# A change to a kernel

A Trainium2 kernel in raw Bass. Each change is traced through the code before it is run; then its result is given, and at the end why.

## The inputs

From the reference program:

~~~python
kernel_name = 'mk_hybrid_d1_jaxref_r8_1bf10c'
~~~

The reference program's inputs, by name, type and shape:

~~~text
L0_attn_a_x: float32 [4, 1024, 128]
L0_attn_a_W_kv: float32 [128, 32]
L0_attn_a_g_kv: float32 [32]
L0_attn_a_W_kdec: float32 [32, 128]
L0_attn_a_W_vdec: float32 [32, 128]
L0_attn_a_W_q: float32 [128, 64]
L0_attn_a_W_qdec: float32 [64, 128]
L0_attn_a_W_krope: float32 [128, 512]
L0_attn_a_W_qrope: float32 [64, 512]
L0_attn_a_W_o: float32 [128, 128]
L0_attn_b_time_decay: float32 [128]
L0_attn_b_time_first: float32 [128]
L0_attn_b_time_mix: float32 [128]
L0_attn_b_Wk: float32 [128, 128]
L0_attn_b_Wv: float32 [128, 128]
L0_attn_b_Wr: float32 [128, 128]
L0_attn_b_Wo: float32 [128, 128]
L0_ffn_W1: float32 [512, 128]
L0_ffn_b1: float32 [512]
L0_ffn_W2: float32 [128, 512]
L0_ffn_b2: float32 [128]
~~~

## The kernel

This version passes the check below. Parts that the changes do not touch are left out, as marked.

~~~python
import numpy as np
import concourse.bass as bass
from concourse import mybir
from contextlib import ExitStack
F32 = mybir.dt.float32
F32R = mybir.dt.float32r
BF16 = mybir.dt.bfloat16
ALU = mybir.AluOpType
ACT = mybir.ActivationFunctionType
AX = mybir.AxisListType
P = 128
B, T, C = 4, 1024, 128
NB = T // P
H = 512
NHEAD, HD, ROPE = 16, 8, 32
QR, KVR = 64, 32
G, HG = 4, 4
SCALE = float(1.0 / np.sqrt(np.float32(HD + ROPE)))
RMS_EPS, LN_EPS = 1e-6, 1e-5
NTERM = 3 * (HD + ROPE)
MROW = NTERM
VW = 32
PRING = 8
STEPS = [(1, j) for j in range(NB)] + [(0, j) for j in range(NB // 2)]
NSTEP = len(STEPS)
PIECES = ([(h, i, 1) for h in range(HG) for i in range(NB // 2, NB)]
          + [(h, i, 0) for h in range(HG) for i in range(NB)])
NEED_FIRST_HALF = HG * NB // 2
NPIECE = len(PIECES)
PER_STEP = 5
UNITS = [("q", 1), ("k", 1), ("q", 0), ("k", 0)]
UNIT_STEP = {1: 0, 2: 1, 3: 2, 4: 3}
HI_STEP = {4: 0, 6: 1, 8: 2, 11: 3}
NDMA = 12
def pieces_at(t):
    return PIECES[PER_STEP * t:PER_STEP * (t + 1)]
def misc_uses(g, last):
    at = {t: [] for t in range(NSTEP)}
    rope_on = not (last and g >= 2)
    if rope_on:
        for t, u in UNIT_STEP.items():
            at[t].append(("rope", u))
    if g > 0:
        at[2].append(("turn", 0))
    at[10].append(("turn", 1))
    if g == 1 and not last:
        at[5].append(("xT", 0))
        at[6].append(("xT", 1))
        at[7].append(("kv", 0))
        at[8].append(("qT", 0))
        at[9].append(("qT", 1))
        at[11] += [("kvT", 0), ("kvT", 1)]
    if g == 2 and not last:
        at[5] += [("qc", 0), ("qc", 1)]
        at[6] += [("kc", 0), ("kc", 1)]
        at[7].append(("v", 0))
        at[8].append(("v", 1))
    if not (last and g == 3):
        at[11].append(("max", 0))
    return at
class Count:
    def __init__(self, keys, start, per, b):
        self.at = {}
        n = list(start)
        for use, key in enumerate(keys):
            bank = use % 2
            n[bank] += 1
            self.at[key] = (bank, b * per[bank] + n[bank])
        self.end = tuple(n)
    def __call__(self, *key):
        return self.at[key]
def bass_attention_block(nc, x, W_kv, g_kv, W_kdec, W_vdec, W_q, W_qdec, W_krope, W_qrope, W_o, tables, x1):
    with ExitStack() as ctx:
        def sb(name, shape, dt=F32):
            return ctx.enter_context(nc.sbuf_tensor(name, shape, dt))
        def sem(name):
            return ctx.enter_context(nc.semaphore(name))
        table = sb("table", [P, 2 * T])
        squares = sb("squares", [P, 3, P])
        cos, sin, ident = table[:, 0:T], table[:, T:2 * T], squares[:, 0, :]
# ... lines 81 to 99 left out
        qT = sb("qT", [QR, T])
# ... lines 101 to 105 left out
        kvT = sb("kvT", [KVR, T])
# ... lines 107 to 113 left out
        raw = sb("raw", [P, 2, T])
        swp = sb("swp", [P, 2, T])
# ... lines 116 to 125 left out
        def bank(name):
            return ctx.enter_context(nc.psum_tensor(name, [P, H], F32))
# ... lines 128 to 137 left out
        rstd_ready = sem("rstd_ready")
# ... lines 139 to 142 left out
        misc_read = [sem(f"misc_read{i}") for i in range(2)]
        rope_mul = sem("rope_mul")
        rope_rounded = sem("rope_rounded")
        rope_split = sem("rope_split")
# ... lines 147 to 160 left out
        x1_rows = x1.rearrange("b (i p) c -> p (b i) c", p=P)
        def lin(b, per, c):
            return b * per + c
        def after(b, g, per, k):
            return b * (G * per) + (g * per + k + 1)
        def nxt(b, g, by):
            return (b + 1, g + by - G) if g + by >= G else (b, g + by)
        def first(b, g=0):
            return isinstance(b, int) and b == 0 and g == 0
        prep_keys = [("xT", 0), ("xT", 1), ("kv", 0), ("qT", 0), ("qT", 1), ("kvT", 0), ("kvT", 1),
# ... lines 171 to 174 left out
        def body_keys(last):
            keys = [(*k, g) for g in range(G) for ks_ in misc_uses(g, last).values() for k in ks_]
            return keys + [("turn_end", 0, 0), ("hT", 0, 0), ("hT", 1, 0), ("wo", 0, 0), ("wo", 1, 0)]
        n_body = len(body_keys(False))
        def body_count(b, last):
            return Count(body_keys(last), prologue.end, ((n_body + 1) // 2, n_body // 2), b)
        def full(eng, use):
            eng.wait_ge(misc_full[use[0]], use[1])
            return misc[use[0]]
        def read(eng, use):
            eng.wait_ge(misc_read[use[0]], use[1])
        block = ctx.enter_context(nc.Block())
        @block.tensor
        def _(pe):
            def take(use):
                bank, n = use
                if not (isinstance(n, int) and n == 1):
                    pe.wait_ge(misc_read[bank], n - 1)
                return misc[bank]
            def give(ins, use):
                ins.then_inc(misc_full[use[0]], 1)
            def prep(bn, name, k, use, count, g):
                ps = take(use)
                cols = slice(k * H, (k + 1) * H)
                if name == "xT":
                    pe.wait_ge(ln_step, lin(bn, 4, 4))
                    for i in range(4):
                        ins = nc.tensor.transpose(ps[:, i * P:(i + 1) * P], xn[:, 4 * k + i, :], ident)
                elif name == "kv":
                    read(pe, count("xT", 0, g))
                    read(pe, count("xT", 1, g))
                    for i in range(NB):
                        ins = nc.tensor.matmul(ps[:, i * KVR:(i + 1) * KVR], xT[:, i * P:(i + 1) * P], w_kv[:],
                                               start=True, stop=True)
                elif name == "qT":
                    ins = nc.tensor.matmul(ps[0:QR, :], w_q[:], xT[:, cols], start=True, stop=True)
                elif name == "kvT":
                    pe.wait_ge(kv_step, lin(bn, 4, 4))
                    for i in range(4):
                        ins = nc.tensor.transpose(ps[0:KVR, i * P:(i + 1) * P], kvn[:, 4 * k + i, :], ident)
                elif name == "qc":
                    ins = nc.tensor.matmul(ps[:, :], w_qdec[:], qT[:, cols], start=True, stop=True)
                elif name == "kc":
                    ins = nc.tensor.matmul(ps[:, :], w_kdec[:], kvT[:, cols], start=True, stop=True)
                elif name == "v":
                    for i in range(4):
                        at = (4 * k + i) * P
                        ins = nc.tensor.matmul(ps[:, i * P:(i + 1) * P], kvT[:, at:at + P], w_vdec[:],
                                               start=True, stop=True)
                give(ins, use)
            def rope_unit(gg, u, use):
                name, k = UNITS[u]
                ps = take(use)
                w, src = (w_qrope, qT) if name == "q" else (w_krope, xT)
                give(nc.tensor.matmul(ps[:, :], w[:, gg, :], src[:, k * H:(k + 1) * H], start=True, stop=True), use)
            def piece(b, g, n):
                h, i, kh = PIECES[n]
                q, k = qs[g % 2], ks[g % 2]
                if n == 0:
                    pe.wait_ge(half_in[1], after(b, g, 16 * NDMA, 16 * NDMA - 1))
                if n == NEED_FIRST_HALF:
                    pe.wait_ge(half_in[0], after(b, g, 16 * NDMA, 16 * NDMA - 1))
                if not (first(b, g) and n < 2):
                    pe.wait_ge(max_done, after(b, g, NPIECE, n - 2))
                end = min(P * (i + 1), H * (kh + 1))
                width = end - kh * H
                wide = max(width, 2 * P)
                diagonal = end == P * (i + 1)
                ps = a_ps[n % 2]
                ins = nc.tensor.matmul(ps[:, 0:wide], q[0:NTERM, h, i * P:(i + 1) * P],
                                       k[0:NTERM, h, kh * H:kh * H + wide], start=True, stop=not diagonal)
                if diagonal:
                    ins = nc.tensor.matmul(ps[:, width - P:width], ident_b[:], future_keys[:],
                                           start=False, stop=True)
                ins.then_inc(a_full, 1)
            def turn_max(b, g, use):
                ps = take(use)
                pe.wait_ge(max_joined, after(b, g, 1, 0))
                give(nc.tensor.transpose(ps[0:HG * NB, 0:P], mx[:, 0, :, :].rearrange("p h i -> p (h i)"), ident), use)
            def scores(b, g, t, h):
                c, j = STEPS[t]
                n = 4 * t + h
                q, k = qs[g % 2], ks[g % 2]
                if n == 0:
                    pe.wait_ge(m_in, after(b, g, 32, 31))
                if not (g == 0 and n < 2):
                    pe.wait_ge(probs_ready, after(b, g, 4 * NSTEP, n - 2))
                q0 = max(c * H, j * P)
                wide0 = min(q0, (c + 1) * H - 2 * P)
                diagonal = j * P >= c * H
                ps = b_ps[n % 2]
                ins = nc.tensor.matmul(ps[:, wide0 - c * H:H], k[0:MROW + 2, h, j * P:(j + 1) * P],
                                       q[0:MROW + 2, h, wide0:(c + 1) * H], start=True, stop=not diagonal)
                if diagonal:
                    d0 = q0 - c * H
                    ins = nc.tensor.matmul(ps[:, d0:d0 + P], ident_b[:], future_rows[:], start=False, stop=True)
                ins.then_inc(b_full, 1)
            def values(b, g, t):
                c, j = STEPS[t]
                lo = max(c * H, j * P) - c * H
                if j == 0 and g > 0:
                    pe.wait_ge(acc_out, lin(b, 2 * G, 2 * g - c))
                if t == 0:
                    pe.wait_ge(v_set, lin(b, 1, 1))
                pe.wait_ge(probs_ready, after(b, g, 4 * NSTEP, 4 * t + 3))
                last_j = NB - 1 if c == 1 else NB // 2 - 1
                for h in range(HG):
                    ins = nc.tensor.matmul(acc[c][32 * h:32 * h + VW, lo:H], v_now[:, j, HG * g + h, :],
                                           probs[:, (4 * t + h) % PRING, lo:H], start=(j == 0), stop=(j == last_j))
                ins.then_inc(pv_done, 1)
            def turn_half(b, g, c, use):
                ps = take(use)
                pe.wait_ge(acc_out, lin(b, 2 * G, 2 * g + 2 - c))
                for i in range(4):
                    ins = nc.tensor.transpose(ps[:, i * P:(i + 1) * P], oT[:, c, i * P:(i + 1) * P], ident)
                give(ins, use)
            def stage(b, g, last, count):
                more = not (last and g == G - 1)
                ba, ga = nxt(b, g, 1)
                br, gr = nxt(b, g, 2)
                for t in range(NSTEP):
                    todo = list(range(NPIECE))[PER_STEP * t:PER_STEP * (t + 1)] if more else []
                    while t == 0 and todo:
                        piece(ba, ga, todo.pop(0))
                    if t == 0 and g > 0:
                        values(b, g - 1, NSTEP - 1)
                    for h in range(HG):
                        scores(b, g, t, h)
                        if todo:
                            piece(ba, ga, todo.pop(0))
                    for n in todo:
                        piece(ba, ga, n)
                    if t > 0:
                        values(b, g, t - 1)
                    for name, k in misc_uses(g, last)[t]:
                        use = count(name, k, g)
                        if name == "rope":
                            if (gr, k) == (0, 0):
                                read(pe, count("qT", 0, 1))
                                read(pe, count("qT", 1, 1))
                            rope_unit(gr, k, use)
                        elif name == "turn":
                            turn_half(b, g - 1 + k, k, use)
                        elif name == "max":
                            turn_max(ba, ga, use)
                        else:
                            if name == "qc" and k == 0:
                                read(pe, count("kvT", 0, 1))
                                read(pe, count("kvT", 1, 1))
                            prep(b + 1, name, k, use, count, g)
            def body(b, last):
                count = body_count(b, last)
                for g in range(G):
                    stage(b, g, last, count)
                values(b, G - 1, NSTEP - 1)
                turn_half(b, G - 1, 0, count("turn_end", 0, 0))
                for k in range(2):
                    use = count("hT", k, 0)
                    ps = take(use)
                    read(pe, count("turn_end", 0, 0))
                    for i in range(4):
                        ins = nc.tensor.transpose(ps[:, i * P:(i + 1) * P], heads[:, 4 * k + i, :], ident)
                    give(ins, use)
                for k in range(2):
                    use = count("wo", k, 0)
                    ps = take(use)
                    read(pe, count("hT", k, 0))
                    for i in range(4):
                        at = (4 * k + i) * P
                        ins = nc.tensor.matmul(ps[:, i * P:(i + 1) * P], headsT[:, at:at + P], w_o[:],
                                               start=True, stop=True)
                    give(ins, use)
# ... lines 347 to 364 left out
        def _(act):
            def prep(bn, name, k, use):
                cols = slice(k * H, (k + 1) * H)
                if name not in ("xT", "qT", "kvT", "qc", "kc", "v"):
                    return
                if name == "v" and k == 0 and not first(bn):
                    act.wait_ge(v_set, lin(bn, 1, 0))
                if name == "qc" and k == 0 and not first(bn):
                    for i in range(2):
                        act.wait_ge(half_in[i], lin(bn, 16 * NDMA * G, 0))
                ps = full(act, use)
                free = misc_read[use[0]]
                if name == "xT":
                    nc.scalar.activation(xT[:, cols], ps[:, :], ACT.Copy).then_inc(free, 1)
                elif name == "qT":
                    nc.scalar.activation(qT[:, cols], ps[0:QR, :], ACT.Copy).then_inc(free, 1)
                elif name == "kvT":
                    nc.scalar.activation(kvT[:, cols], ps[0:KVR, :], ACT.Copy, scale=g_col[:, 0:1]).then_inc(free, 1)
                elif name == "v":
                    nc.scalar.activation(v_next[:, 4 * k:4 * k + 4, :].rearrange("p i c -> p (i c)"), ps[:, :],
                                         ACT.Copy).then_inc(free, 1)
                else:
                    x_ = 0 if name == "qc" else 1
                    nc.scalar.activation(cont_hi[:, x_, cols], ps[:, :], ACT.Copy).then_inc(cont_rounded, 1)
            def rope_rows(b, g, u, use):
                name, k = UNITS[u]
                x_ = 0 if name == "q" else 1
                cols = slice(k * H, (k + 1) * H)
                ps = full(act, use)
                if not first(b, g):
                    act.wait_ge(rope_split, after(b, g, 4, u - 4))
                nc.scalar.activation(raw[:, x_, cols], ps[:, :], ACT.Copy)
                nc.scalar.activation(swp[0:64, x_, cols], ps[64:128, :], ACT.Copy)
                nc.scalar.activation(swp[64:128, x_, cols], ps[0:64, :], ACT.Copy).then_inc(misc_read[use[0]], 1)
            def exponential(b, g, t, h):
                c, j = STEPS[t]
                n = 4 * t + h
                lo = max(c * H, j * P) - c * H
                act.wait_ge(b_full, after(b, g, 4 * NSTEP, n))
                if h == 0 and not (g == 0 and t < 2):
                    act.wait_ge(pv_done, after(b, g, NSTEP, t - 2))
                nc.scalar.activation(probs[:, n % PRING, lo:H], b_ps[n % 2][:, lo:H], ACT.Exp,
                                     scale=SCALE).then_inc(probs_ready, 1)
            def copies(b, g, t, last, count):
                br, gr = nxt(b, g, 2)
                for name, k in misc_uses(g, last)[t]:
                    if name == "rope":
                        rope_rows(br, gr, k, count(name, k, g))
                    else:
                        prep(b + 1, name, k, count(name, k, g))
            def body(b, last):
                count = body_count(b, last)
                for g in range(G):
                    for t in range(NSTEP):
                        exponential(b, g, t, 0)
                        exponential(b, g, t, 1)
                        if t > 0:
                            copies(b, g, t - 1, last, count)
                        exponential(b, g, t, 2)
                        exponential(b, g, t, 3)
                    copies(b, g, NSTEP - 1, last, count)
                for k in range(2):
                    use = count("hT", k, 0)
                    ps = full(act, use)
                    nc.scalar.activation(headsT[:, k * H:(k + 1) * H], ps[:, :], ACT.Copy).then_inc(misc_read[use[0]], 1)
            act.wait_ge(consts_in, 16 * NCONST)
            act.wait_ge(minus_rows_in, 16 * 2 * HG)
# ... lines 432 to 440 left out
        def _(dve):
            def ln_stats(bn):
                dve.wait_ge(x_in, lin(bn, 16, 16))
                for i in range(NB):
                    ins = nc.vector.bn_stats(stats[:, i, :], xn[:, i, :])
                ins.then_inc(ln_step, 1)
                dve.wait_ge(ln_step, lin(bn, 4, 1))
                for i in range(NB):
                    ins = nc.vector.bn_aggr(mv[:, i, :], stats[:, i, :])
                ins.then_inc(ln_step, 1)
                dve.wait_ge(ln_step, lin(bn, 4, 2))
                nc.vector.tensor_scalar(var_eps[:], mv[:, :, 1], LN_EPS, None, ALU.add).then_inc(ln_step, 1)
            def ln_apply(bn):
                dve.wait_ge(rstd_ready, lin(bn, 2, 1))
                for i in range(NB):
                    ins = nc.vector.tensor_scalar(xn[:, i, :], xn[:, i, :], mv[:, i, 0:1], rstd[:, i:i + 1],
                                                  ALU.subtract, ALU.mult)
                ins.then_inc(ln_step, 1)
            def kv_squares(bn, use):
                ps = full(dve, use)
                nc.vector.tensor_copy(kvn[:].rearrange("p i r -> p (i r)"), ps[:, 0:NB * KVR]).then_inc(misc_read[use[0]], 1)
                read(dve, use)
                nc.vector.tensor_tensor(kvsq[:], kvn[:], kvn[:], ALU.mult).then_inc(kv_step, 1)
                dve.wait_ge(kv_step, lin(bn, 4, 1))
                nc.vector.tensor_reduce(kvss[:], kvsq[:], AX.X, ALU.add).then_inc(kv_step, 1)
                dve.wait_ge(kv_step, lin(bn, 4, 2))
                nc.vector.tensor_scalar(kvms[:], kvss[:], 1.0 / KVR, RMS_EPS, ALU.mult, ALU.add).then_inc(kv_step, 1)
            def kv_apply(bn):
                dve.wait_ge(rstd_ready, lin(bn, 2, 2))
                for i in range(NB):
                    ins = nc.vector.tensor_scalar(kvn[:, i, :], kvn[:, i, :], kvr[:, i:i + 1], None, ALU.mult)
                ins.then_inc(kv_step, 1)
            def content_low(bn, name, k, use):
                x_ = 0 if name == "qc" else 1
                cols = slice(k * H, (k + 1) * H)
                dve.wait_ge(cont_rounded, lin(bn, 4, 2 * x_ + k + 1))
                ps = misc[use[0]]
                nc.vector.tensor_tensor(cont_lo[:, x_, cols], ps[:, :], cont_hi[:, x_, cols].bitcast(F32),
                                        ALU.subtract).then_inc(misc_read[use[0]], 1)
            def set_v(bn, use):
                read(dve, use)
                nc.vector.tensor_copy(v_now[:, :, :, 0:HD], v_next[:].rearrange("p i (h d) -> p i h d", d=HD)).then_inc(v_set, 1)
            def rope_round(b, g, u):
                name, k = UNITS[u]
                x_ = 0 if name == "q" else 1
                cols = slice(k * H, (k + 1) * H)
                dve.wait_ge(rope_mul, after(b, g, 12, 3 * u + 2))
                if not first(b, g):
                    dve.wait_ge(half_in[k], after(b, g, 16 * NDMA, -1))
                nc.vector.tensor_copy(rope_hi[:, x_, cols], raw[:, x_, cols]).then_inc(rope_rounded, 1)
            def maximum(b, g, n):
                h, i, kh = PIECES[n]
                width = min(P * (i + 1), H * (kh + 1)) - kh * H
                dve.wait_ge(a_full, after(b, g, NPIECE, n))
                if n == 0 and not first(b, g):
                    dve.wait_ge(max_joined, after(b, g, 1, -1))
                nc.vector.tensor_reduce(mx[:, kh, h, i:i + 1], a_ps[n % 2][:, 0:width], AX.X, ALU.max).then_inc(max_done, 1)
            def join_max(b, g):
                dve.wait_ge(max_done, after(b, g, NPIECE, NPIECE - 1))
                half = NB // 2
                nc.vector.tensor_tensor(mx[:, 0, :, half:NB], mx[:, 0, :, half:NB], mx[:, 1, :, half:NB],
                                        ALU.max).then_inc(max_joined, 1)
            def split_max(b, g, use):
                ps = full(dve, use)
                if not first(b, g):
                    dve.wait_ge(m_in, after(b, g, 32, -1))
                nc.vector.tensor_copy(m_hi[:], ps[0:HG * NB, 0:P]).then_inc(max_rounded, 1)
                dve.wait_ge(max_rounded, after(b, g, 1, 0))
                nc.vector.tensor_tensor(m_lo[:], ps[0:HG * NB, 0:P], m_hi[:].bitcast(F32),
                                        ALU.subtract).then_inc(misc_read[use[0]], 1)
            def copy_acc(b, g, c):
                dve.wait_ge(pv_done, after(b, g, NSTEP, NB - 1 if c == 1 else NSTEP - 1))
                nc.vector.tensor_copy(oT[:, c, :], acc[c][:, :]).then_inc(acc_out, 1)
            def normalise(b, g, c, use):
                ps = full(dve, use)[:, :].rearrange("p (i h v) -> p i h v", i=4, v=VW)
                nc.vector.reciprocal(rsum[:, c, :, :], ps[:, :, :, HD]).then_inc(rsum_ready, 1)
                dve.wait_ge(rsum_ready, lin(b, 2 * G, 2 * g + 2 - c))
                w = HG * HD
                dst = heads[:, 4 * c:4 * c + 4, g * w:(g + 1) * w].rearrange("p i (h d) -> p i h d", d=HD)
                nc.vector.tensor_tensor(dst, ps[:, :, :, 0:HD],
                                        rsum[:, c, :, :].unsqueeze(3).broadcast_to([P, 4, HG, HD]),
                                        ALU.mult).then_inc(misc_read[use[0]], 1)
            def body(b, last):
                count = body_count(b, last)
                for g in range(G):
                    more = not (last and g == G - 1)
                    ba, ga = nxt(b, g, 1)
                    br, gr = nxt(b, g, 2)
                    for t in range(NSTEP):
                        if more:
                            for n in list(range(NPIECE))[PER_STEP * t:PER_STEP * (t + 1)]:
                                maximum(ba, ga, n)
                        if t == 1 and g > 0:
                            copy_acc(b, g - 1, 0)
                        if t == 3 and g > 0:
                            normalise(b, g - 1, 0, count("turn", 0, g))
                        if t == 9:
                            copy_acc(b, g, 1)
                            if more:
                                join_max(ba, ga)
                        if t == 11:
                            normalise(b, g, 1, count("turn", 1, g))
                        if t in HI_STEP and not (last and g >= 2):
                            rope_round(br, gr, HI_STEP[t])
                        if not last and (g, t) == (0, 3):
                            ln_stats(b + 1)
                        if not last and (g, t) == (1, 0):
                            ln_apply(b + 1)
                        if not last and (g, t) == (1, 8):
                            kv_squares(b + 1, count("kv", 0, 1))
                        if not last and (g, t) == (1, 10):
                            kv_apply(b + 1)
                        if not last and g == 2 and t in (6, 7):
                            for k in range(2):
                                name = "qc" if t == 6 else "kc"
                                content_low(b + 1, name, k, count(name, k, 2))
                    if more:
                        split_max(ba, ga, count("max", 0, g))
                copy_acc(b, G - 1, 0)
                normalise(b, G - 1, 0, count("turn_end", 0, 0))
                if not last:
                    set_v(b + 1, count("v", 1, 2))
                for k in range(2):
                    use = count("wo", k, 0)
                    ps = full(dve, use)
                    if k == 0:
                        dve.wait_ge(xres_in, lin(b, 16, 16))
                    rows = xres[:, 4 * k:4 * k + 4, :].rearrange("p i c -> p (i c)")
                    nc.vector.tensor_tensor(rows, ps[:, :], rows, ALU.add).then_inc(misc_read[use[0]], 1)
            nc.vector.memset(headsT[0:2, :], -1.0).then_inc(setup_done, 1)
            dve.wait_ge(consts_in, 16 * NCONST)
            nc.vector.tensor_copy(ident_b[:], squares[:, 0, :]).then_inc(setup_done, 1)
# ... lines 573 to 597 left out
                maximum(0, 0, n)
            join_max(0, 0)
            split_max(0, 0, prologue("max", 0, 0))
            for b in range(B - 1):
                body(b, False)
            body(B - 1, True)
        @block.gpsimd
        def _(pool):
            def power(bn, which):
                if which == 0:
                    pool.wait_ge(ln_step, lin(bn, 4, 3))
                    nc.gpsimd.tensor_tensor(rstd[:], var_eps[:], half_neg[:], ALU.pow).then_inc(rstd_ready, 1)
                else:
                    pool.wait_ge(kv_step, lin(bn, 4, 3))
                    nc.gpsimd.tensor_tensor(kvr[:], kvms[:], half_neg[:], ALU.pow).then_inc(rstd_ready, 1)
            def rope(b, g, u, use):
                name, k = UNITS[u]
                x_ = 0 if name == "q" else 1
                cols = slice(k * H, (k + 1) * H)
                r, s = raw[:, x_, cols], swp[:, x_, cols]
                read(pool, use)
                nc.gpsimd.tensor_tensor(r, r, cos[:, cols], ALU.mult).then_inc(rope_mul, 1)
                nc.gpsimd.tensor_tensor(s, s, sin[:, cols], ALU.mult).then_inc(rope_mul, 1)
                pool.wait_ge(rope_mul, after(b, g, 12, 3 * u + 1))
                nc.gpsimd.tensor_tensor(r, r, s, ALU.add).then_inc(rope_mul, 1)
                pool.wait_ge(rope_rounded, after(b, g, 4, u))
                if not first(b, g):
                    pool.wait_ge(half_in[k], after(b, g, 16 * NDMA, -1))
                nc.gpsimd.tensor_tensor(rope_lo[:, x_, cols], r, rope_hi[:, x_, cols].bitcast(F32),
                                        ALU.subtract).then_inc(rope_split, 1)
            def body(b, last):
                count = body_count(b, last)
                for g in range(G):
                    br, gr = nxt(b, g, 2)
                    for u in range(4):
                        if not last and (g, u) == (0, 2):
                            power(b + 1, 0)
                        if not last and (g, u) == (1, 3):
                            power(b + 1, 1)
                        if not (last and g >= 2):
                            rope(br, gr, u, count("rope", u, g))
            nc.gpsimd.memset(half_neg[:], -0.5).then_inc(ones_set, 1)
            nc.gpsimd.memset(v_now[:], 1.0).then_inc(ones_set, 1)
            pool.wait_ge(ones_set, 2)
            pool.wait_ge(consts_in, 16 * NCONST)
            power(0, 0)
            power(0, 1)
            for gg in range(2):
                for u in range(4):
                    rope(0, gg, u, prologue("rope", u, gg))
            for b in range(B - 1):
                body(b, False)
            body(B - 1, True)
        @block.sync
        def _(sp):
            def load_x(bn):
                sp.dma_start(xn[:], x_rows[:, bass.ds(bn * NB, NB), :]).then_inc(x_in, 16)
            def fill(b, g, k):
                sp.wait_ge(rope_split, after(b, g, 4, 1 if k == 1 else 3))
                q, kk = qs[g % 2], ks[g % 2]
                cols = slice(k * H, (k + 1) * H)
                w = HG * HD
                for x_, dst, order in ((0, q, (0, 0, 1)), (1, kk, (0, 1, 0))):
                    for n, low in enumerate(order):
                        r = (rope_lo if low else rope_hi)[:, x_, cols]
                        c = (cont_lo if low else cont_hi)[g * w:(g + 1) * w, x_, cols]
                        sp.dma_start(dst[ROPE * n:ROPE * (n + 1), :, cols].bitcast(F32), r.bitcast(F32)).then_inc(half_in[k], 16)
                        r0 = 3 * ROPE + HD * n
                        sp.dma_start(dst[r0:r0 + HD, :, cols].bitcast(F32), c.bitcast(F32)).then_inc(half_in[k], 16)
            def fill_max(b, g, use):
                read(sp, use)
                q = qs[g % 2]
                sp.dma_start(q[MROW:MROW + 1, :, :].bitcast(F32), m_hi[:].bitcast(F32)).then_inc(m_in, 16)
                sp.dma_start(q[MROW + 1:MROW + 2, :, :].bitcast(F32), m_lo[:].bitcast(F32)).then_inc(m_in, 16)
            def body(b, last):
                count = body_count(b, last)
                if not last:
                    load_x(b + 1)
                for g in range(G):
                    ba, ga = nxt(b, g, 1)
                    br, gr = nxt(b, g, 2)
                    if g == 3:
                        sp.dma_start(xres[:], x_rows[:, bass.ds(b * NB, NB), :]).then_inc(xres_in, 16)
                    if not (last and g >= 2):
                        if g == 2:
                            read(sp, count("kc", 1, 2))
                        sp.wait_ge(b_full, after(b, g, 4 * NSTEP, 4 * NB - 1))
                        fill(br, gr, 1)
                    if not (last and g == G - 1):
                        fill_max(ba, ga, count("max", 0, g))
                    if not (last and g >= 2):
                        sp.wait_ge(b_full, after(b, g, 4 * NSTEP, 4 * NSTEP - 1))
                        fill(br, gr, 0)
                for k in range(2):
                    read(sp, count("wo", k, 0))
                sp.dma_start(x1_rows[:, bass.ds(b * NB, NB), :], xres[:]).then_inc(x1_out, 16)
                sp.wait_ge(x1_out, lin(b, 16, 16))
            sources = [(table[:], tables[:, 0:2 * T]), (squares[:].rearrange("p a c -> p (a c)"), tables[:, 2 * T:2 * T + 3 * P]),
                       (w_q[:], W_q), (w_kv[:], W_kv), (w_vdec[:], W_vdec), (w_o[:], W_o),
# ... lines 697 to 708 left out
            for gg in range(2):
                for k in (1, 0):
                    fill(0, gg, k)
            fill_max(0, 0, prologue("max", 0, 0))
            for b in range(B - 1):
                body(b, False)
            body(B - 1, True)
NCONST = 11
SETUP = 4 + 4 * G
_ROWS = ["L0_attn_a_x", "L0_attn_a_W_kv", "L0_attn_a_g_kv", "L0_attn_a_W_kdec", "L0_attn_a_W_vdec", "L0_attn_a_W_q",
         "L0_attn_a_W_qdec", "L0_attn_a_W_krope", "L0_attn_a_W_qrope", "L0_attn_a_W_o"]
def shape_tables():
    inv_freq = 1.0 / 10000.0 ** (np.arange(0, ROPE, 2, dtype=np.float32) / ROPE)
    freqs = np.outer(np.arange(T, dtype=np.float32), inv_freq)
    emb = np.concatenate([freqs, freqs], -1).astype(np.float32)
    sign = np.where(np.arange(ROPE) < ROPE // 2, -1.0, 1.0).astype(np.float32)[:, None]
    cos = np.repeat(np.cos(emb).T, HG, 0)
    sin = np.repeat(np.sin(emb).T * sign, HG, 0)
    future = np.where(np.arange(P)[None, :] > np.arange(P)[:, None], -3.0e38, 0.0)
    return np.concatenate([cos, sin, np.eye(P), future, future.T], 1).astype(np.float32)
FF = 4 * C
NF = FF // P
NCH = 4
CHUNKS = B * T // H
PER_BATCH = T // H
NUNIT = 3 * CHUNKS
K_CLAMP, K_EPS = 60.0, 1e-16
def bass_mlp_rwkv_blocks(nc, x1, time_decay, time_first, time_mix, Wk, Wv, Wr, Wo, W1, b1, W2, b2, tables, out):
    with ExitStack() as ctx:
        def sb(name, shape, dt=F32):
            return ctx.enter_context(nc.sbuf_tensor(name, shape, dt))
        def sem(name):
            return ctx.enter_context(nc.semaphore(name))
# ... lines 742 to 789 left out
        def bank(name):
            return ctx.enter_context(nc.psum_tensor(name, [P, H], F32))
# ... lines 792 to 836 left out
        def phase(u):
            return u // CHUNKS
        def is_ff(u):
            return 0 <= u < NUNIT and phase(u) != 1
        def is_rwkv(u):
            return 0 <= u < NUNIT and phase(u) == 1
        def ff_before(u):
            return min(u, CHUNKS) + max(u - 2 * CHUNKS, 0)
        def rw_before(u):
            return min(max(u - CHUNKS, 0), CHUNKS)
        def banks_before(u):
            return NF * ff_before(u) + 3 * rw_before(u)
# ... lines 849 to 868 left out
            def turn_rows(u):
                pe.wait_ge(xh_ready, u + 1)
                if u >= 2:
                    pe.wait_ge(t_read, u - 1)
                    if is_ff(u - 2):
                        pe.wait_ge(lo_ready, ff_before(u - 2) + 1)
                for i in range(NCH):
                    ins = nc.tensor.transpose(t_ps[u % 2][:, i * P:(i + 1) * P], xh[:, u % 2, i, :], ident2[:])
                ins.then_inc(t_full, 1)
# ... lines 878 to 887 left out
            def hidden(u):
                pe.wait_ge(lo_ready, ff_before(u) + 1)
                for f in range(NF):
                    free_bank(u, f)
                    nc.tensor.matmul(u_ps[f][:, :], w1T[:, f, :], xT_hi[:, u % 2, :], start=True, stop=False)
                    nc.tensor.matmul(u_ps[f][:, :], w1T[:, f, :], xT_lo[:, u % 2, :], start=False, stop=True).then_inc(u_full, 1)
            def outputs(u):
                n = ff_before(u)
                pe.wait_ge(hid_split, NF * (n + 1))
                if n > 0:
                    pe.wait_ge(y_read, n)
                for f in range(NF):
                    nc.tensor.matmul(y_ps[:, :], w2T[:, f, :], hid_hi[:, u % 2, f, :], start=(f == 0), stop=False)
                    ins = nc.tensor.matmul(y_ps[:, :], w2T[:, f, :], hid_lo[:, u % 2, f, :], start=False, stop=(f == NF - 1))
                ins.then_inc(y_full, 1)
            def turn_outputs(u):
                pe.wait_ge(y_read, ff_before(u) + 1)
                if u > 0:
                    pe.wait_ge(added, u)
                for i in range(NCH):
                    ins = nc.tensor.transpose(z_ps[:, i * P:(i + 1) * P], yT[:, i * P:(i + 1) * P], ident2[:])
                ins.then_inc(z_full, 1)
            def kvr(u):
                pe.wait_ge(mix_done, rw_before(u) + 1)
                for f in range(3):
                    free_bank(u, f)
                    nc.tensor.matmul(u_ps[f][:, :], wrT[:, f, :], xm[:, :], start=True, stop=True).then_inc(u_full, 1)
            def project(u):
                pe.wait_ge(pool_step, 3 * (rw_before(u) + 1))
                pe.wait_ge(added, u)
                for i in range(NCH):
                    ins = nc.tensor.matmul(z_ps[:, i * P:(i + 1) * P], mixed[:, i * P:(i + 1) * P], wrT[:, 3, :],
                                           start=True, stop=True)
                ins.then_inc(z_full, 1)
# ... lines 922 to 949 left out
        def _(act):
            def rows(u):
                act.wait_ge(t_full, u + 1)
                if is_ff(u):
                    if u >= 2 and is_ff(u - 2):
                        act.wait_ge(u_full, banks_before(u - 1))
                    nc.scalar.activation(xT_hi[:, u % 2, :], t_ps[u % 2][:, :], ACT.Copy).then_inc(t_read, 1)
                else:
                    n = rw_before(u)
                    if n >= 2:
                        act.wait_ge(mix_done, n - 1)
                    nc.scalar.activation(xw[:, u % 2, 1:1 + H], t_ps[u % 2][:, :], ACT.Copy).then_inc(t_read, 1)
                    if n % PER_BATCH:
                        nc.scalar.activation(xw[:, u % 2, 0:1], xw[:, 1 - u % 2, H:1 + H], ACT.Copy).then_inc(edge_moved, 1)
                        act.wait_ge(edge_moved, n // PER_BATCH + 1)
                    act.wait_ge(t_read, u + 1)
                    if n > 0:
                        act.wait_ge(mix_done, n)
                    nc.scalar.activation(xa[:, :], xw[:, u % 2, 0:H], ACT.Copy, scale=unmix[:, 0:1]).then_inc(mix_a, 1)
            def gelus(u):
                n = ff_before(u)
                for f in range(NF):
                    act.wait_ge(u_full, banks_before(u) + f + 1)
                    if n > 0:
                        act.wait_ge(hid_split, NF * (n - 1) + f + 1)
                    nc.scalar.activation(hid[:, f, :], u_ps[f][:, :], ACT.Gelu, bias=b1_col[:, f:f + 1]).then_inc(gelu_done, 1)
            def out_rows_(u):
                n = ff_before(u)
                act.wait_ge(y_full, n + 1)
                if n > 0:
                    act.wait_ge(z_full, u)
                nc.scalar.activation(yT[:, :], y_ps[:, :], ACT.Identity, bias=b2_col[:, 0:1]).then_inc(y_read, 1)
            def rwkv_maps(u):
# ... lines 983 to 994 left out
                if n > 0:
                    act.wait_ge(pool_step, 3 * n - 2)
                nc.scalar.activation(wkv0[:, :], kv[:, :], ACT.Copy, scale=first_w[:, 0:1]).then_inc(wkv_now, 1)
                act.wait_ge(u_full, banks_before(u) + 3)
                if n > 0:
# ... lines 1000 to 1021 left out
        def _(dve):
            def stats_of(u):
# ... lines 1024 to 1035 left out
                dve.wait_ge(stat_step, 3 * u + 2)
                nc.vector.tensor_scalar(ve[:, u % 2, :], mv2[:, u % 2, :, 1], LN_EPS, None, ALU.add).then_inc(stat_step, 1)
            def apply(u):
                n = u % CHUNKS
                dve.wait_ge(rs_ready, u + 1)
                if u >= 2:
                    dve.wait_ge(t_full, u - 1)
                for i in range(NCH):
                    ins = nc.vector.tensor_scalar(xh[:, u % 2, i, :], xs[:, n * NCH + i, :], mv2[:, u % 2, i, 0:1],
                                                  rs[:, u % 2, i:i + 1], ALU.subtract, ALU.mult)
                ins.then_inc(xh_ready, 1)
            def low_rows(u):
                dve.wait_ge(t_read, u + 1)
                if u >= 2 and is_ff(u - 2):
                    dve.wait_ge(u_full, banks_before(u - 1))
                nc.vector.tensor_tensor(xT_lo[:, u % 2, :], t_ps[u % 2][:, :], xT_hi[:, u % 2, :].bitcast(F32),
                                        ALU.subtract).then_inc(lo_ready, 1)
            def hidden_high(u):
                n = ff_before(u)
                for f in range(NF):
                    dve.wait_ge(gelu_done, NF * n + f + 1)
                    if n >= 2:
                        dve.wait_ge(y_full, n - 1)
                    nc.vector.tensor_copy(hid_hi[:, u % 2, f, :], hid[:, f, :]).then_inc(hi_ready, 1)
            def add(u):
                n = u % CHUNKS
                dve.wait_ge(z_full, u + 1)
                rows = xs[:, n * NCH:(n + 1) * NCH, :].rearrange("p i c -> p (i c)")
                nc.vector.tensor_tensor(rows, z_ps[:, :], rows, ALU.add).then_inc(added, 1)
            def mix(u):
                n = rw_before(u)
                dve.wait_ge(mix_a, n + 1)
                if n > 0:
                    dve.wait_ge(u_full, banks_before(u))
                nc.vector.scalar_tensor_tensor(xm[:, :], xw[:, u % 2, 1:1 + H], cols_in[:, 2:3], xa[:, :],
                                               ALU.mult, ALU.add).then_inc(mix_done, 1)
            def rwkv_sums(u):
                n = rw_before(u)
                p_ = u % 2
                dve.wait_ge(u_full, banks_before(u) + 1)
                if n > 0:
                    dve.wait_ge(exp_done, n)
                nc.vector.tensor_scalar(kmin[:, :], u_ps[0][:, :], K_CLAMP, None, ALU.min).then_inc(kmin_done, 1)
                start = [0.0, 0.0]
                if n % PER_BATCH:
# ... lines 1081 to 1087 left out
                if n > 0:
                    dve.wait_ge(wkv_now, n)
                    dve.wait_ge(scanned, 2 * n)
                nc.vector.tensor_tensor(kv[:, :], u_ps[1][:, :], ek[:, :], ALU.mult).then_inc(kv_done, 1)
                rate_ = decay[:, 0:1].broadcast_to([P, H])
                if n >= 2:
                    dve.wait_ge(den_step, 2 * n - 3)
                    dve.wait_ge(pool_step, 3 * n - 5)
                nc.vector.tensor_tensor_scan(sk[:, p_, 1:1 + H], rate_, ek[:, :], start[0], ALU.mult, ALU.add).then_inc(scanned, 1)
                dve.wait_ge(kv_done, n + 1)
                nc.vector.tensor_tensor_scan(skv[:, p_, 1:1 + H], rate_, kv[:, :], start[1], ALU.mult, ALU.add).then_inc(scanned, 1)
            def rwkv_ratio(u):
                n = rw_before(u)
# ... lines 1101 to 1113 left out
            for m, w in enumerate((w1, w2)):
                nc.vector.tensor_reduce(wsum[:, m:m + 1], w[:], AX.XY, ALU.add, apply_absolute_value=True).then_inc(abs_sum, 1)
            nc.vector.tensor_scalar(unmix[:], cols_in[:, 2:3], -1.0, 1.0, ALU.mult, ALU.add).then_inc(unmix_ready, 1)
            stats_of(0)
            apply(0)
# ... lines 1119 to 1121 left out
                def step(k, ins):
                    ins.then_inc(tern, 1)
                    dve.wait_ge(tern, 8 * m + k)
# ... lines 1125 to 1158 left out
        @block.gpsimd
        def _(pool):
            def power(u):
                pool.wait_ge(stat_step, 3 * u + 3)
                nc.gpsimd.tensor_tensor(rs[:, u % 2, :], ve[:, u % 2, :], half_neg2[:], ALU.pow).then_inc(rs_ready, 1)
            def hidden_low(u):
                n = ff_before(u)
                for f in range(NF):
                    pool.wait_ge(hi_ready, NF * n + f + 1)
                    nc.gpsimd.tensor_tensor(hid_lo[:, u % 2, f, :], hid[:, f, :], hid_hi[:, u % 2, f, :].bitcast(F32),
                                            ALU.subtract).then_inc(hid_split, 1)
            def rwkv_products(u):
                n = rw_before(u)
                p_ = u % 2
                pool.wait_ge(scanned, 2 * n + 2)
                pool.wait_ge(wkv_now, n + 1)
                if n > 0:
                    pool.wait_ge(pool_step, 3 * n)
                nc.gpsimd.tensor_tensor(wkv[:, :], wkv0[:, :], skv[:, p_, 0:H], ALU.add).then_inc(pool_step, 1)
                pool.wait_ge(den_step, 2 * n + 2)
# ... lines 1179 to 1198 left out
NLOAD = 11 + NF
_INS = ["L0_attn_a_x", "L0_attn_a_W_kv", "L0_attn_a_g_kv", "L0_attn_a_W_kdec", "L0_attn_a_W_vdec", "L0_attn_a_W_q",
# ... lines 1201 to 1203 left out
def kernel(**inputs):
# ... lines 1205 to 1208 left out
    for name in _INS + _INS2:
        a = np.ascontiguousarray(inputs[name])
        arrays[name] = a
        aps[name] = nc.dram_tensor(name, a.shape, mybir.dt.from_np(a.dtype), kind="ExternalInput").ap()
    arrays["tables"] = shape_tables()
    tables = nc.dram_tensor("tables", arrays["tables"].shape, F32, kind="ExternalInput").ap()
    x1 = nc.dram_tensor("x1", (B, T, C), F32, kind="Internal").ap()
    out = nc.dram_tensor("out", (B, T, C), F32, kind="ExternalOutput").ap()
# ... lines 1217 to 1221 left out
~~~

## The check

Each version is built for the chip and then run in the instruction-level simulator with its race detector on. The run must end, and the outputs must be finite and agree with the reference within bounds. A version can fail by a data race, a semaphore race, a deadlock, NaN or inf, wrong values, a read of memory that it has not written, or a refusal by the build. The simulator fills memory that was never written with NaN and refuses most reads of bytes that still belong to an earlier tile.

## Change 1, to the kernel above

~~~diff
--- before.py
+++ after.py
@@ -27,13 +27,16 @@
           + [(h, i, 0) for h in range(HG) for i in range(NB)])
 NEED_FIRST_HALF = HG * NB // 2
 NPIECE = len(PIECES)
-PER_STEP = 5
+SHARE = [5] * 4 + [4] * 7 + [0]
+LAST_SHARE = max(t for t in range(NSTEP) if SHARE[t])
+assert sum(SHARE) == NPIECE
 UNITS = [("q", 1), ("k", 1), ("q", 0), ("k", 0)]
 UNIT_STEP = {1: 0, 2: 1, 3: 2, 4: 3}
 HI_STEP = {4: 0, 6: 1, 8: 2, 11: 3}
 NDMA = 12
 def pieces_at(t):
-    return PIECES[PER_STEP * t:PER_STEP * (t + 1)]
+    start = sum(SHARE[:t])
+    return list(range(start, start + SHARE[t]))
 def misc_uses(g, last):
     at = {t: [] for t in range(NSTEP)}
     rope_on = not (last and g >= 2)
@@ -49,7 +52,8 @@
         at[7].append(("kv", 0))
         at[8].append(("qT", 0))
         at[9].append(("qT", 1))
-        at[11] += [("kvT", 0), ("kvT", 1)]
+        at[10].append(("kvT", 0))
+        at[11].append(("kvT", 1))
     if g == 2 and not last:
         at[5] += [("qc", 0), ("qc", 1)]
         at[6] += [("kc", 0), ("kc", 1)]
@@ -288,40 +292,42 @@
                 for i in range(4):
                     ins = nc.tensor.transpose(ps[:, i * P:(i + 1) * P], oT[:, c, i * P:(i + 1) * P], ident)
                 give(ins, use)
+            def spare(b, g, t, last, count):
+                ba, ga = nxt(b, g, 1)
+                br, gr = nxt(b, g, 2)
+                for name, k in misc_uses(g, last)[t]:
+                    use = count(name, k, g)
+                    if name == "rope":
+                        if (gr, k) == (0, 0):
+                            read(pe, count("qT", 0, 1))
+                            read(pe, count("qT", 1, 1))
+                        rope_unit(gr, k, use)
+                    elif name == "turn":
+                        turn_half(b, g - 1 + k, k, use)
+                    elif name == "max":
+                        turn_max(ba, ga, use)
+                    else:
+                        if name == "qc" and k == 0:
+                            read(pe, count("kvT", 0, 1))
+                            read(pe, count("kvT", 1, 1))
+                        prep(b + 1, name, k, use, count, g)
             def stage(b, g, last, count):
                 more = not (last and g == G - 1)
                 ba, ga = nxt(b, g, 1)
-                br, gr = nxt(b, g, 2)
                 for t in range(NSTEP):
-                    todo = list(range(NPIECE))[PER_STEP * t:PER_STEP * (t + 1)] if more else []
-                    while t == 0 and todo:
-                        piece(ba, ga, todo.pop(0))
-                    if t == 0 and g > 0:
-                        values(b, g - 1, NSTEP - 1)
+                    todo = pieces_at(t) if more else []
                     for h in range(HG):
                         scores(b, g, t, h)
                         if todo:
                             piece(ba, ga, todo.pop(0))
+                        if h == 1:
+                            spare(b, g, t, last, count)
+                    if t > 0:
+                        values(b, g, t - 1)
+                    elif g > 0:
+                        values(b, g - 1, NSTEP - 1)
                     for n in todo:
                         piece(ba, ga, n)
-                    if t > 0:
-                        values(b, g, t - 1)
-                    for name, k in misc_uses(g, last)[t]:
-                        use = count(name, k, g)
-                        if name == "rope":
-                            if (gr, k) == (0, 0):
-                                read(pe, count("qT", 0, 1))
-                                read(pe, count("qT", 1, 1))
-                            rope_unit(gr, k, use)
-                        elif name == "turn":
-                            turn_half(b, g - 1 + k, k, use)
-                        elif name == "max":
-                            turn_max(ba, ga, use)
-                        else:
-                            if name == "qc" and k == 0:
-                                read(pe, count("kvT", 0, 1))
-                                read(pe, count("kvT", 1, 1))
-                            prep(b + 1, name, k, use, count, g)
             def body(b, last):
                 count = body_count(b, last)
                 for g in range(G):
@@ -393,9 +399,7 @@
                 ps = full(act, use)
                 if not first(b, g):
                     act.wait_ge(rope_split, after(b, g, 4, u - 4))
-                nc.scalar.activation(raw[:, x_, cols], ps[:, :], ACT.Copy)
-                nc.scalar.activation(swp[0:64, x_, cols], ps[64:128, :], ACT.Copy)
-                nc.scalar.activation(swp[64:128, x_, cols], ps[0:64, :], ACT.Copy).then_inc(misc_read[use[0]], 1)
+                nc.scalar.activation(raw[:, x_, cols], ps[:, :], ACT.Copy).then_inc(misc_read[use[0]], 1)
             def exponential(b, g, t, h):
                 c, j = STEPS[t]
                 n = 4 * t + h
@@ -484,7 +488,7 @@
                 name, k = UNITS[u]
                 x_ = 0 if name == "q" else 1
                 cols = slice(k * H, (k + 1) * H)
-                dve.wait_ge(rope_mul, after(b, g, 12, 3 * u + 2))
+                dve.wait_ge(rope_mul, after(b, g, 16, 4 * u + 3))
                 if not first(b, g):
                     dve.wait_ge(half_in[k], after(b, g, 16 * NDMA, -1))
                 nc.vector.tensor_copy(rope_hi[:, x_, cols], raw[:, x_, cols]).then_inc(rope_rounded, 1)
@@ -527,17 +531,14 @@
                     ba, ga = nxt(b, g, 1)
                     br, gr = nxt(b, g, 2)
                     for t in range(NSTEP):
-                        if more:
-                            for n in list(range(NPIECE))[PER_STEP * t:PER_STEP * (t + 1)]:
-                                maximum(ba, ga, n)
+                        if t == LAST_SHARE + 1 and more:
+                            join_max(ba, ga)
                         if t == 1 and g > 0:
                             copy_acc(b, g - 1, 0)
                         if t == 3 and g > 0:
                             normalise(b, g - 1, 0, count("turn", 0, g))
                         if t == 9:
                             copy_acc(b, g, 1)
-                            if more:
-                                join_max(ba, ga)
                         if t == 11:
                             normalise(b, g, 1, count("turn", 1, g))
                         if t in HI_STEP and not (last and g >= 2):
@@ -548,12 +549,15 @@
                             ln_apply(b + 1)
                         if not last and (g, t) == (1, 8):
                             kv_squares(b + 1, count("kv", 0, 1))
-                        if not last and (g, t) == (1, 10):
+                        if not last and (g, t) == (1, 9):
                             kv_apply(b + 1)
                         if not last and g == 2 and t in (6, 7):
                             for k in range(2):
                                 name = "qc" if t == 6 else "kc"
                                 content_low(b + 1, name, k, count(name, k, 2))
+                        if more:
+                            for n in pieces_at(t):
+                                maximum(ba, ga, n)
                     if more:
                         split_max(ba, ga, count("max", 0, g))
                 copy_acc(b, G - 1, 0)
@@ -610,15 +614,23 @@
                 else:
                     pool.wait_ge(kv_step, lin(bn, 4, 3))
                     nc.gpsimd.tensor_tensor(kvr[:], kvms[:], half_neg[:], ALU.pow).then_inc(rstd_ready, 1)
+                pool.wait_ge(rstd_ready, lin(bn, 2, which + 1))
             def rope(b, g, u, use):
                 name, k = UNITS[u]
                 x_ = 0 if name == "q" else 1
                 cols = slice(k * H, (k + 1) * H)
                 r, s = raw[:, x_, cols], swp[:, x_, cols]
                 read(pool, use)
+                if not (first(b, g) and u == 0):
+                    pool.wait_ge(rope_split, after(b, g, 4, u - 1))
+                for n, (to, at) in enumerate(((0, P // 2), (P // 2, 0))):
+                    if n == 1:
+                        pool.wait_ge(rope_mul, after(b, g, 16, 4 * u))
+                    nc.gpsimd.tensor_tensor(swp[to:to + P // 2, x_, cols], raw[at:at + P // 2, x_, cols],
+                                            sin[at:at + P // 2, cols], ALU.mult).then_inc(rope_mul, 1)
+                pool.wait_ge(rope_mul, after(b, g, 16, 4 * u + 1))
                 nc.gpsimd.tensor_tensor(r, r, cos[:, cols], ALU.mult).then_inc(rope_mul, 1)
-                nc.gpsimd.tensor_tensor(s, s, sin[:, cols], ALU.mult).then_inc(rope_mul, 1)
-                pool.wait_ge(rope_mul, after(b, g, 12, 3 * u + 1))
+                pool.wait_ge(rope_mul, after(b, g, 16, 4 * u + 2))
                 nc.gpsimd.tensor_tensor(r, r, s, ALU.add).then_inc(rope_mul, 1)
                 pool.wait_ge(rope_rounded, after(b, g, 4, u))
                 if not first(b, g):
@@ -721,7 +733,7 @@
     inv_freq = 1.0 / 10000.0 ** (np.arange(0, ROPE, 2, dtype=np.float32) / ROPE)
     freqs = np.outer(np.arange(T, dtype=np.float32), inv_freq)
     emb = np.concatenate([freqs, freqs], -1).astype(np.float32)
-    sign = np.where(np.arange(ROPE) < ROPE // 2, -1.0, 1.0).astype(np.float32)[:, None]
+    sign = np.where(np.arange(ROPE) < ROPE // 2, 1.0, -1.0).astype(np.float32)[:, None]
     cos = np.repeat(np.cos(emb).T, HG, 0)
     sin = np.repeat(np.sin(emb).T * sign, HG, 0)
     future = np.where(np.arange(P)[None, :] > np.arange(P)[:, None], -3.0e38, 0.0)
~~~

### Trace

1. Hunks in order.
- `PER_STEP` becomes `SHARE`; `pieces_at` returns piece numbers.
- `misc_uses`: kvT0 moves from step 11 to step 10 of stage 1.
- PE `stage`: misc work goes into `spare` after score h=1. `values` comes before leftover pieces, and step 0 no longer starts with pieces.
- ACT `rope_rows`: the two swp copies go, and the raw copy now increments misc_read.
- DVE `rope_round`: the rope_mul wait has period 16.
- DVE body: join_max goes to step LAST_SHARE+1, kv_apply to (1,9), and the maxima to the end of each step.
- Pool: `power` waits on its own result. `rope` builds swp from raw times sin across partition halves, with waits.
- `shape_tables`: the sign is flipped.

2. Shares. SHARE sums to 20+28+0=48, and NPIECE is 16+32=48. pieces_at(0)=0..4, pieces_at(3)=15..19, pieces_at(6)=28..31, pieces_at(10)=44..47, pieces_at(11) is empty. LAST_SHARE=10, so join_max runs at t=11 and waits for max_done of piece 47, whose maximum DVE issued at t=10. PE and DVE draw from the same function, so the order is equal on both.

3. Can PE and DVE block each other? PE piece start+2 of step t waits for the maximum of piece start, which DVE reaches only after its other step-t work. That work must not need anything PE issues later than that piece.
- t=1: copy_acc(g-1,0) waits for values(g-1,11), issued in PE step 0.
- t=3: normalise needs turn0 from step 2.
- t=9: copy_acc(g,1) waits for pv_done index 7, and values(g,7) is issued in step 8.
- (1,8): kv_squares needs kv from step 7.
- t=6: content_low needs ACT `copies(5)`, which follows exponential(6,1). That needs scores(6,1), ahead of piece 29. At t=7 the same holds with scores(7,1) ahead of piece 33.
- t=11 has no pieces.
No cycle here.

4. Misc banks, stage 1, alternating A and B: rope0(1)A, rope1(2)B, turn0(2)A, rope2(3)B, rope3(4)A, xT0(5)B, xT1(6)A, kv(7)B, qT0(8)A, qT1(9)B, turn1(10)A, kvT0(10)B, kvT1(11)A, max(11)B. Each `take` needs the use two places earlier to have been read.
- turn0 needs rope0, which ACT `copies(1)` reads after exponential(2,1); `spare(2)` comes after scores(2,1).
- rope3 needs turn0, read by normalise at DVE t=3.
- qT1 needs kv, read at DVE t=8.
- kvT0 needs qT1, read by ACT `copies(9)` after exponential(10,1).
- kvT1 needs turn1, read by normalise at t=11, after join_max, which needs only past pieces.
- max needs kvT0, read by `copies(10)` after exponential(11,1); turn_max also waits for max_joined, the first job of DVE t=11.
All are met.

5. Stage 2: qc0(5)B, qc1A, kc0(6)B, kc1A, v0(7)B, v1(8)A, turn1(10)B, max(11)A. kc0 waits for content_low of qc0 at DVE t=6, which precedes the t=6 maxima and needs only ACT `copies(5)`. v0 waits for kc0 at t=7 in the same way. ACT's half_in wait for qc0 asks for every fill of batch b; the last, fill(b,3,0), is issued by SP at the end of stage 1. The wait for kvT1's reading is met by ACT `copies(11)` of stage 1. Body keys still number 45, since only the step of kvT0 inside stage 1 changes, so the per-bank totals hold.

6. Does kv_apply at (1,9) find its input? It waits for rstd_ready 2 of the batch. Pool issues power(b+1,1) before rope unit 3, hence after unit 2, whose rope_rounded comes from DVE t=8, one step earlier. power itself waits for kv_step 3, given by kv_squares at (1,8). PE's kvT0 at step 10 waits `kv_step, lin(bn, 4, 4)`, so kvn is read only after the scaling. This closes.

7. Step 0 with scores first. scores(b,g,0,0) waits for m_in of (b,g). SP's fill_max for it sits in stage g-1 and needs split_max at DVE's end of stage g-1, which needs max from PE step 11. The pieces delayed behind it belong to the next group, and nothing in fill_max needs them. Piece 16, at step 3, waits for half_in[0], whose fill SP also issued in stage g-1.

8. `values` order. values(b,g-1,11) is issued after the four scores of step 0. ACT's exponential(b,g,1,0) waits for it before reusing ring slots 4..7; exponential(b,g,0,0) asks only for values(g-1,10), issued in step 11. values(b,g,0) waits acc_out 2g-1 and values(b,g,8) waits 2g, so acc banks are not overwritten before DVE copied them. scores still wait for probs_ready n-2.

9. Rope counts. Per unit rope_mul rises by 2+1+1=4, 16 per group. Unit 0 of (0,0): the second half waits for ≥1, the cos product for ≥2, the add for ≥3, DVE for ≥4. Unit 3: 13, 14, 15, 16. Group 1 unit 0: 17 onward. All increments come from Pool in a self-waited chain, so no wait can be met by another's increment. DVE is the only other waiter printed.

10. Pool ordering. The Trainium skill's GPSIMD page says that consecutive Pool instructions are not a barrier when one core reads what another wrote. The halves read raw[64:128] and write swp[0:64], then the reverse. The in-place `r*cos` overwrites raw only after the ≥4u+2 wait, and the add reads swp after ≥4u+3. The next unit waits for rope_split of the previous one: unit 0 of (0,0) skips it, having no predecessor. power's added wait asks for lin(bn,2,which+1), exactly the increment just issued: 1, then 2, then 3 for batch 1.

11. Who writes swp and raw? ACT writes all 128 partitions of raw, incrementing misc_read on that same instruction; Pool `read`s it before use. swp is written in both halves by Pool before the add. ACT overwrites raw only after rope_split of the same unit one group earlier, and that subtraction follows rope_rounded, so DVE's read of raw is also past.

12. Values. sin rows are dims repeated four times, so rows 0..63 are dims 0..15 and rows 64..127 dims 16..31 with equal frequencies. swp[0:64] was raw[64:128] times -sin; now it uses rows 64..127, whose flipped sign is -1. swp[64:128] uses rows 0..63, sign +1. The numbers are equal.

13. Legality. Both inputs of each half start at the same partition (64 or 0), are fp32 in SBUF, and the output starts 64 away. Does Pool accept an output on other partitions than its inputs? The Trainium skill's GPSIMD page speaks of each core working on its native 16 partitions, and does not say that start partitions must match. This stays a residual doubt. The PSUM reads of misc remain with ACT and DVE.

14. mx reuse: maxima of the next stage follow split_max, which waits for the PE transpose of mx. The last batch's stage 3 has neither pieces nor max nor join, on PE and DVE alike.

15. Nothing found fails. The riskiest access is Pool's partition-shifted product into swp beside the in-place update of raw; `pool.wait_ge(rope_mul, after(b, g, 16, 4 * u + 1))` closes it. The forecast is a pass, with doubt over the shifted operands and over left-out prologue lines.

Verdict before the run: it passes the check (chance of passing: 84 in 100).

### Result

The version passed the check.

## Why change 1 passed

A near version failed with a data race:

~~~text
RaceCondition: Serialization hazard (Pool instruction with Q7 core 4 reading SBUF partitions 64-79 then Pool instruction with Q7 core 0 reading SBUF partitions 64-79): the earlier instruction is Pool instruction #14 and engine Pool is only synchronized with Pool instructions through #13 when the current instruction issues; two Q7 cores both reading, or both writing, the same 16 SBUF partitions at the same time can corrupt data and hang the Pool engine (seen on trn2 hardware). Make the Pool engine wait for the earlier instruction's completion before it issues the current one.
Earlier instruction:
[cut]
~~~

From that version to this one:

~~~diff
--- before.py
+++ after.py
@@ -615,4 +615,5 @@
                     pool.wait_ge(kv_step, lin(bn, 4, 3))
                     nc.gpsimd.tensor_tensor(kvr[:], kvms[:], half_neg[:], ALU.pow).then_inc(rstd_ready, 1)
+                pool.wait_ge(rstd_ready, lin(bn, 2, which + 1))
             def rope(b, g, u, use):
                 name, k = UNITS[u]
@@ -621,5 +622,9 @@
                 r, s = raw[:, x_, cols], swp[:, x_, cols]
                 read(pool, use)
-                for to, at in ((0, P // 2), (P // 2, 0)):
+                if not (first(b, g) and u == 0):
+                    pool.wait_ge(rope_split, after(b, g, 4, u - 1))
+                for n, (to, at) in enumerate(((0, P // 2), (P // 2, 0))):
+                    if n == 1:
+                        pool.wait_ge(rope_mul, after(b, g, 16, 4 * u))
                     nc.gpsimd.tensor_tensor(swp[to:to + P // 2, x_, cols], raw[at:at + P // 2, x_, cols],
                                             sin[at:at + P // 2, cols], ALU.mult).then_inc(rope_mul, 1)
@@ -640,8 +645,8 @@
                         if not last and (g, u) == (0, 2):
                             power(b + 1, 0)
+                        if not last and (g, u) == (1, 3):
+                            power(b + 1, 1)
                         if not (last and g >= 2):
                             rope(br, gr, u, count("rope", u, g))
-                        if not last and (g, u) == (1, 3):
-                            power(b + 1, 1)
             nc.gpsimd.memset(half_neg[:], -0.5).then_inc(ones_set, 1)
             nc.gpsimd.memset(v_now[:], 1.0).then_inc(ones_set, 1)
~~~

The riskiest place is Pool's half-width product: `raw[at:at + P // 2, x_, cols]` begins at partition 64 when `n == 0`. Cores are counted from the start partition, so core 0 reads 64-79 there. In a full-width instruction starting at 0, core 4 reads those partitions. The rule comes from the message: two cores must not read, or write, the same 16 partitions at once. The GPSIMD page adds that consecutive Pool instructions are not a barrier.

The message's order, core 4 then core 0, fits a full-width instruction followed by the first half product. Instruction #14 is not named. It is likely either a preceding rope's subtraction or a `power`. This version closes both: `pool.wait_ge(rope_split, after(b, g, 4, u - 1))` waits for the preceding subtraction, and `pool.wait_ge(rstd_ready, lin(bn, 2, which + 1))` for the power. The return to full width is held by the wait on `4 * u + 1`, which stands outside the differing lines.

The moved `power(b + 1, 1)` matters separately. After unit 3 it would follow a wait for `rope_round` at t == 11, while `kv_apply` at (1, 9) waits for that power: a cycle. The near version has that order, but the message shown reports only the race, so the cycle is read from the code. The unit-to-unit waits count exactly: unit 0 of a later group asks for 4 per completed group, and only the very first unit skips the wait.

The trace in hindsight. Step 10 decided the Pool ordering: it found the `rope_split` and `rstd_ready` waits and their counts. Its reason was only one core reading what another wrote. It missed the hazard that the near version met, two cores reading the same partitions, so its coverage is partial. Step 6 placed the second power before unit 3 correctly, without drawing out the cycle that this avoids. The run settles, for this simulator, step 13's doubt about an output starting 64 partitions from its inputs, and it shows that the printed and unprinted prologue work together. It does not settle chip behaviour. Step 15 left a doubt over the prologue lines that are left out.

To carry over. When a Pool instruction's operand is moved to another start partition, recount which core touches each 16 partitions, and check for a completion wait against Pool neighbours whose operands start elsewhere, even where they share no data.
